# A change to a kernel

A Trainium2 kernel in raw Bass. Each change is traced through the code before it is run; then its result is given, and at the end why.

## The inputs

From the reference program:

~~~python
kernel_name = 'mk_early_fusion_d1_tok_img1024_r4_bf4429'
~~~

The reference program's inputs, by name, type and shape:

~~~text
x: float32 [64, 3, 96, 96]
txt: float32 [64, 32, 256]
L0_tok_W: float32 [768, 256]
L0_tok_b: float32 [256]
L0_tok_class_token: float32 [1, 1, 256]
L0_tok_pos_emb: float32 [1, 37, 256]
L0_attn_W_Q: float32 [256, 256]
L0_attn_W_K: float32 [256, 256]
L0_attn_W_V: float32 [256, 256]
L0_attn_W_O: float32 [256, 256]
L0_ffn_w_gate: float32 [8, 256]
L0_ffn_w_in: float32 [8, 1024, 256]
L0_ffn_w_out: float32 [8, 256, 1024]
~~~

## The kernel

This version passes the check below. Parts that the changes do not touch are left out, as marked.

~~~python
from contextlib import ExitStack
import concourse.bass as bass
from concourse import mybir
ALU = mybir.AluOpType
ACT = mybir.ActivationFunctionType
AX_X = mybir.AxisListType.X
F32 = mybir.dt.float32
F32R = mybir.dt.float32r
BF16 = mybir.dt.bfloat16
U32 = mybir.dt.uint32
P = 128
B, CIN, IMG, PATCH = 64, 3, 96, 16
NPATCH = (IMG // PATCH) ** 2
TXT = 32
S = 1 + NPATCH + TXT
D, H, E, HID = 256, 16, 8, 1024
HD = D // H
DC = D // P
KP = CIN * PATCH * PATCH // P
JC = HID // P
EPS = 1e-5
TILES = (S + 1) // 2
PATCH_TILES = NPATCH // 2
XSLOT = 6
SP1 = S + 1
HC = H // DC
QUAD = 4
GS = 4
GT = GS * S
GROUPS = B // GS
STEPS = GS * DC
VW = 2 * HD + 2
NBIAS = S + 6
def after(engine, semaphore, value):
    if isinstance(value, int) and value <= 0:
        return
    engine.wait_ge(semaphore, value)
def fusion_block(nc, x_t, base, posb, sel, w_patch, w_qkv, w_o, w_g, w_in, w_out, ident_d, bias_l_d, bias_r_d,
                 head_mask_d, iota_d, out):
    ctx = ExitStack()
    with ctx:
        def sb(name, shape, dt=F32):
            return ctx.enter_context(nc.sbuf_tensor(name, shape, dt))
        def sem(name):
            return ctx.enter_context(nc.semaphore(name))
        hid = sb("hid", [P, TILES, D])
        feat = sb("feat", [P, DC, B, S])
        feat_flat = feat[:].rearrange("p c b t -> p c (b t)")
        feat_tb = feat[:].rearrange("p c b t -> p c t b")
# ... lines 50 to 65 left out
        gtmp = sb("gtmp", [P, 8, E])
        gidx = sb("gidx", [P, E], U32)
        psum = ctx.enter_context(nc.psum_tensor("psum", [P, 8, 512], F32))
# ... lines 69 to 87 left out
        ot_ready, me_ready, me_hi_done, me_done = sem("ot_ready"), sem("me_ready"), sem("me_hi_done"), sem("me_done")
        ot_done = sem("ot_done")
        kbd_ready = sem("kbd_ready")
        s_ready, max_done, shifted_ready = sem("s_ready"), sem("max_done"), sem("shifted_ready")
        probs_ready, pt_ready, pt_hi_done, pt_lo_done = (sem("probs_ready"), sem("pt_ready"), sem("pt_hi_done"),
                                                         sem("pt_lo_done"))
        pv_ready, otmp_ready, o_read, on_ready = sem("pv_ready"), sem("otmp_ready"), sem("o_read"), sem("on_ready")
        of_hi, of_lo = sem("of_hi"), sem("of_lo")
        wo_ready, mid_ready = sem("wo_ready"), sem("mid_ready")
        n2_ready, x2t_ready, x2_hi, x2_lo = sem("n2_ready"), sem("x2t_ready"), sem("x2_hi_done"), sem("x2_lo_done")
        g_ready, g_read, gd_ready, ge_ready, gates_ready = (sem("g_ready"), sem("g_read"), sem("gd_ready"),
                                                            sem("ge_ready"), sem("gates_ready"))
        moe_ready, moe_read = sem("moe_ready"), sem("moe_read")
        out_done = sem("out_done")
        early = ExitStack()
        xs = early.enter_context(nc.sbuf_tensor("xs", [P, XSLOT, KP, P], F32))
        wp = early.enter_context(nc.sbuf_tensor("wp", [P, KP, D], F32))
        posb_s = early.enter_context(nc.sbuf_tensor("posb_s", [3, TILES, D], F32))
        sel_s = early.enter_context(nc.sbuf_tensor("sel_s", [3, 2, P], F32))
        raw_qkv = early.enter_context(nc.sbuf_tensor("raw_qkv", [P, DC, 3 * D], F32))
        raw_o = early.enter_context(nc.sbuf_tensor("raw_o", [P, DC, D], F32))
        raw_g = early.enter_context(nc.sbuf_tensor("raw_g", [P, DC, E], F32))
        early.close()
        late = ExitStack()
        def lsb(name, shape, dt=F32):
            return late.enter_context(nc.sbuf_tensor(name, shape, dt))
        of_h, of_l = lsb("of_h", [P, 2, DC, P], F32R), lsb("of_l", [P, 2, DC, P], F32R)
        x2_h, x2_l = lsb("x2_h", [P, 2, DC, P], F32R), lsb("x2_l", [P, 2, DC, P], F32R)
        acc = lsb("acc", [P, 2, D])
        late.close()
        mid = ExitStack()
        def msb(name, shape, dt=F32):
            return mid.enter_context(nc.sbuf_tensor(name, shape, dt))
# ... lines 121 to 126 left out
        rowmax = msb("rowmax", [S, 2, HC])
        probs = msb("probs", [S, 2, HC * SP1])
# ... lines 129 to 135 left out
        PAIRS = TILES // 2
        PATCH_PAIRS = PATCH_TILES // 2
        LAST = TILES - 1
        def token_columns(view, pair, j):
            if isinstance(pair, int):
                tile = 2 * pair + j
                if tile == PATCH_TILES:
                    return view[:, :, 0:NPATCH + 2:NPATCH + 1, :]
                if tile == LAST:
                    return view[:, :, S - 1:S, :]
                first = 2 * tile + (1 if tile < PATCH_TILES else 0)
                return view[:, :, first:first + 2, :]
            raise ValueError(pair)
        def looped_columns(view, pair, j, patch):
            return view[:, :, bass.ds(pair * 4 + 2 * j + (1 if patch else 0), 2), :]
        def pairs(engine, step):
            step(0, lambda v, j: token_columns(v, 1, j))
            with engine.Fori(1, PATCH_PAIRS - 1) as n:
                step(n, lambda v, j: looped_columns(v, n + 1, j, True))
            step(PATCH_PAIRS - 1, lambda v, j: token_columns(v, PATCH_PAIRS, j))
            with engine.Fori(PATCH_PAIRS, PAIRS - 1) as n:
                step(n, lambda v, j: looped_columns(v, n + 1, j, False))
            step(PAIRS - 1, lambda v, j: token_columns(v, PAIRS, j))
        E_BANK, T_BANK = 0, XSLOT // 2
        ROUNDS = PATCH_TILES // XSLOT
        PB = XSLOT // 2
        def embed_bank(slot):
            return psum[:, E_BANK + slot, :].rearrange("p (j d) -> p j d", j=2)
        def turned_bank(slot):
            return psum[:, T_BANK + slot, :].rearrange("p (c j r) -> p c j r", c=DC, j=2)
        PT_BANK, O_BANK, M_BANK = 4, 6, 7
        M = psum[:, M_BANK, :]
        def last_bank_free(pe, g, kind, step, last_group=False):
# ... lines 169 to 188 left out
        def projected(pe, g, step):
            semaphore = (q_ready, k_ready, vt_ready, v_ready)[step // 2]
            pe.wait_ge(semaphore, g * 2 + (step % 2 + 1))
        def group_pairs(engine, group):
            with engine.Fori(0, (GROUPS - 2) // 2) as r:
                group(r * 2 + 1, 1, r)
                group(r * 2 + 2, 0, r + 1)
        def group_columns(g):
            if isinstance(g, int):
                return feat_flat[:, :, g * GT:(g + 1) * GT]
            return feat_flat[:, :, bass.ds(g * GT, GT)]
        def sample_columns(sample):
            if isinstance(sample, int):
                return feat_flat[:, :, sample * S:(sample + 1) * S]
            return feat_flat[:, :, bass.ds(sample * S, S)]
        def me_slice(t, e, half):
            if isinstance(e, int):
                return t[:, half, e, :]
            return t[:, half, bass.ds(e, 1), :].rearrange("p o d -> p (o d)")
        def pt_banks():
            return psum[0:S, PT_BANK:PT_BANK + 2, 0:QUAD * SP1].rearrange("p b (h q) -> p b h q", q=SP1)[:, :, :, 0:S]
        def o_bank():
            return psum[0:S, O_BANK, 0:HC * VW].rearrange("p (h v) -> p h v", v=VW)
        @block.sync
        def _(sp):
            sp.dma_start(wp[:], w_patch).then_inc(w_in_sem, 16)
            sp.dma_start(posb_s[:], posb).then_inc(w_in_sem, 16)
            sp.dma_start(sel_s[:], sel).then_inc(w_in_sem, 16)
            for n in range(XSLOT // 2):
                sp.dma_start(xs[:, 2 * n:2 * n + 2], x_t[2 * n:2 * n + 2].rearrange("i p c t -> p i c t")
                             ).then_inc(x_in[n], 16)
            sp.dma_start(ident[:], ident_d).then_inc(c_in, 16)
            sp.dma_start(head_mask[:], head_mask_d).then_inc(c_in, 16)
            sp.dma_start(iota[:], iota_d).then_inc(c_in, 16)
            sp.dma_start(bias_l[:], bias_l_d).then_inc(c_in, 16)
            sp.dma_start(bias_r[:], bias_r_d).then_inc(c_in, 16)
            with sp.Fori(1, PATCH_TILES // XSLOT) as r:
                for n in range(XSLOT // 2):
                    sp.wait_ge(emb_ready, r * PB + (n + 1 - PB))
                    sp.dma_start(xs[:, 2 * n:2 * n + 2],
                                 x_t[bass.ds(r * XSLOT + 2 * n, 2)].rearrange("i p c t -> p i c t")
                                 ).then_inc(x_in[n], 16)
            sp.dma_start(hid[:, PATCH_TILES:LAST, :], base[0:(LAST - PATCH_TILES) * P].rearrange(
                "(i p) d -> p i d", p=P)).then_inc(base_in, 16)
            sp.dma_start(hid[0:B, LAST, :], base[(LAST - PATCH_TILES) * P:]).then_inc(base_in, 16)
            sp.dma_start(raw_qkv[:], w_qkv).then_inc(wq_in, 16)
            sp.dma_start(raw_o[:], w_o).then_inc(wq_in, 16)
            sp.dma_start(raw_g[:], w_g).then_inc(wq_in, 16)
            sp.dma_start(win_s[:], w_in[0]).then_inc(exp_in, 16)
            sp.dma_start(wout_s[:], w_out[0]).then_inc(exp_in, 16)
            with sp.Fori(1, E) as e:
                sp.wait_ge(me_ready, e * 2)
                sp.dma_start(win_s[:], w_in[bass.ds(e, 1)].rearrange("e p j d -> p (e j) d")).then_inc(exp_in, 16)
                sp.dma_start(wout_s[:], w_out[bass.ds(e, 1)].rearrange("e p j d -> p (e j) d")).then_inc(exp_in, 16)
            def store(n, token_of):
                for j in range(2):
                    sp.wait_ge(moe_read, n * (2 * E) + E * (j + 1))
                    for u in range(2):
                        src = hid[B * u:B * u + B, bass.ds(n * 2 + j, 1), :].rearrange("b o d -> b (o d)")
                        sp.dma_start(out[:, token_of(j, u), :].rearrange("b o d -> b (o d)"), src
                                     ).then_inc(out_done, 16)
            with sp.Fori(0, PATCH_PAIRS) as n:
                store(n, lambda j, u: bass.ds(n * 4 + (2 * j + u + 1), 1))
            store(PATCH_PAIRS, lambda j, u: [slice(0, 1), slice(NPATCH + 1, NPATCH + 2)][u] if j == 0
                  else slice(2 * PATCH_TILES + 2 + u, 2 * PATCH_TILES + 3 + u))
            with sp.Fori(PATCH_PAIRS + 1, PAIRS) as n:
                store(n, lambda j, u: bass.ds(n * 4 + (2 * j + u), 1))
            sp.wait_ge(moe_read, E * TILES)
            sp.dma_start(out[:, S - 1, :], hid[0:B, LAST, :]).then_inc(out_done, 16)
            sp.wait_ge(out_done, 16 * S)
        @block.tensor
        def _(pe):
            mm = nc.tensor.matmul
            def mm3(dst, l_hi, l_lo, r_hi, r_lo, start, stop):
                mm(dst, l_hi, r_hi, start=start, stop=False)
                mm(dst, l_lo, r_hi, start=False, stop=False)
                return mm(dst, l_hi, r_lo, start=False, stop=stop)
            def position(tile):
                if isinstance(tile, int):
                    return posb_s[:, tile, :]
                return posb_s[:, bass.ds(tile, 1), :].rearrange("p o d -> p (o d)")
# ... lines 270 to 320 left out
            def misc(g, step):
                if step < 3 * DC:
                    project(g, step)
                else:
                    turn_v(g, step - 3 * DC)
            def scores(par, step, s):
                c, sample = step % DC, step // DC
                pe.wait_ge(kbd_ready, s + 1)
                after(pe, shifted_ready, s - 1)
                for quad in range(HC // QUAD):
                    dst = psum[0:S, 2 * c + quad, 0:QUAD * SP1]
                    lhs = slice(sample * S, (sample + 1) * S)
                    hs = slice(quad * QUAD, (quad + 1) * QUAD)
                    b0 = (c * HC + quad * QUAD) * SP1
                    mm(dst, bias_l[:], bias_r[:, b0:b0 + QUAD * SP1], start=True, stop=False)
                    last = mm3(dst, qt_hi[:, par, c, lhs], qt_lo[:, par, c, lhs],
                               kbd_hi[:, c, hs, :].rearrange("p h k -> p (h k)"),
                               kbd_lo[:, c, hs, :].rearrange("p h k -> p (h k)"), False, True)
                last.then_inc(s_ready, 1)
            def turn_probs(step, s):
                c = step % DC
                pe.wait_ge(probs_ready, s + 1)
                after(pe, pt_lo_done, s)
                for h in range(HC):
# ... lines 345 to 369 left out
            def group(g, par, e, last_group=False):
                for step in range(STEPS):
                    s = g * STEPS + step
                    nxt = (step + 1) % STEPS
                    if not (last_group and step == STEPS - 1):
                        if nxt == 0:
                            pe.wait_ge(q_ready, g * DC + 2 * DC)
                        scores(par if nxt else 1 - par, nxt, s + 1)
                    turn_probs(step, s)
                    if step % 2 and not (isinstance(g, int) and g == 0 and step == 1):
                        last_bank_free(pe, g, "out", step, last_group)
                        turn_out(g * GS + (step // 2 - 1))
                    if not (isinstance(g, int) and g == 0 and step == 0):
                        weigh(par if step else 1 - par, (step - 1) % STEPS, s - 1)
                    if step == 2:
                        last_bank_free(pe, g, "expert", step, last_group)
                        expert(e, par)
                    if not last_group:
                        last_bank_free(pe, g, "proj", step)
                        misc(g + 1, step)
                    if step == 0:
                        pe.wait_ge(v_ready, g * 2 + 2)
# ... lines 392 to 427 left out
                               wg_hi[:, c, :], wg_lo[:, c, :], c == 0, c == DC - 1)
                last.then_inc(g_ready, 1)
            def experts(i, j, e2, rows=P):
                after(pe, moe_read, i * E + (2 * e2 + 2 - E))
                for c in range(DC):
                    last = mm3(psum[0:rows, e2, :], x2_h[:, j, c, 0:rows], x2_l[:, j, c, 0:rows],
                               me_hi[:, c, 2 * e2:2 * e2 + 2, :].rearrange("p e d -> p (e d)"),
                               me_lo[:, c, 2 * e2:2 * e2 + 2, :].rearrange("p e d -> p (e d)"),
                               c == 0, c == DC - 1)
                last.then_inc(moe_ready, 1)
            def tile3(i, j, rows=P, next_rows=P):
                if next_rows:
                    out_projection(i + 1, 1 - j, next_rows)
                experts(i, j, 0, rows)
                experts(i, j, 1, rows)
                if next_rows:
                    turn_mid(i + 1, 1 - j, next_rows)
                experts(i, j, 2, rows)
                if next_rows:
                    gate(i + 1, 1 - j, next_rows)
                experts(i, j, 3, rows)
            def pair3(n, columns):
                last_pair = isinstance(n, int) and n == PAIRS - 1
                tile3(n * 2, 0)
                tile3(n * 2 + 1, 1, next_rows=B if last_pair else P)
# ... lines 453 to 458 left out
        def _(act):
            nc.scalar.preload_act_table_set("natural_log_exp_and_others")
            def copy(dst, src, scale=1.0):
                return nc.scalar.activation(dst, src, ACT.Copy, scale=scale)
            def guess(n, j=0, width=2, rows=P):
                act.wait_ge(var_ready, n + 1)
                v, lg, g = (root[0:rows, k, j:j + width] for k in range(3))
                nc.scalar.activation(lg, v, ACT.Ln).then_inc(log_ready, 1)
                act.wait_ge(log_ready, n + 1)
                nc.scalar.activation(g, lg, ACT.Exp, scale=-0.5).then_inc(guess_ready, 1)
            def embedded(n, slot):
                act.wait_ge(emb_ready, n + 1)
                copy(hid[:, bass.ds(n * 2, 2), :], embed_bank(slot)).then_inc(emb_read, 1)
            def turned(n, slot, dst):
                act.wait_ge(normed_used, n + 1)
                copy(dst, turned_bank(slot).rearrange("p c j (t b) -> p c (j t) b", b=B)).then_inc(feat_ready, 1)
            def patch_columns(n):
                return feat_tb[:, :, bass.ds(n * 4 + 1, 4), :]
# ... lines 477 to 502 left out
            def split(g):
                after(act, proj_ready, g * STEPS + (3 * DC - STEPS))
                copy(xg_hi[:], group_columns(g)).then_inc(xs_hi, 1)
            def misc(g, par, step):
                if step < 2 * DC:
                    act.wait_ge(proj_ready, g * STEPS + (step + 1))
                    if step < DC:
                        copy(qt_hi[:, par, step, :], M[:, 0:GT], HD ** -0.5).then_inc(proj_hi, 1)
                    else:
                        copy(kt_hi[:, par, step - DC, :, 0:S], M[:, 0:GT].rearrange("p (s t) -> p s t", s=GS)).then_inc(proj_hi, 1)
                elif step < 3 * DC:
                    act.wait_ge(proj_ready, g * STEPS + (step + 1))
                    copy(vt[:, step - 2 * DC, :], M[:, 0:GT]).then_inc(vt_ready, 1)
                else:
                    act.wait_ge(proj_ready, g * STEPS + (step + 1))
                    half = step - 3 * DC
                    copy(v2[:, par, 2 * half:2 * half + 2, :, 0:HD],
                         M[0:S, :].rearrange("p (s h d) -> p s h d", s=2, h=H)).then_inc(proj_hi, 1)
            def exponentials(step, s):
                c = step % DC
                act.wait_ge(shifted_ready, s + 1)
                nc.scalar.activation(probs[:, c, :], probs[:, c, :], ACT.Exp).then_inc(probs_ready, 1)
            def probs_hi(step, s):
                c = step % DC
                act.wait_ge(pt_ready, s + 1)
                after(act, pv_ready, s - 1)
                copy(pt_hi[:, c, :, 0:S].rearrange("p (b h) q -> p b h q", b=2), pt_banks()).then_inc(pt_hi_done, 1)
            def out_low(s):
                act.wait_ge(pv_ready, s + 1)
                after(act, o_read, s)
                copy(otmp[:], o_bank()[:, :, HD:2 * HD]).then_inc(otmp_ready, 1)
            def out_turned(sample):
                act.wait_ge(ot_ready, sample + 1)
                copy(sample_columns(sample), M[:, 0:DC * S].rearrange("p (c t) -> p c t", c=DC)
                     ).then_inc(ot_done, 1)
            def expert(g, e, par):
                act.wait_ge(me_ready, g + 1)
                copy(me_slice(me_hi, e, par), M[:, 0:D]).then_inc(me_hi_done, 1)
            def group(g, par, e, last_group=False):
                for step in range(STEPS):
                    s = g * STEPS + step
                    if step == 0 and not last_group:
                        split(g + 1)
                    probs_hi(step, s)
                    if not (last_group and step == STEPS - 1):
                        exponentials((step + 1) % STEPS, s + 1)
                    if step % 2 and not (isinstance(g, int) and g == 0 and step == 1):
                        out_turned(g * GS + (step // 2 - 1))
                    if not (isinstance(g, int) and g == 0 and step == 0):
                        out_low(s - 1)
                    if step == 2:
                        expert(g, e, par)
                    if not last_group:
                        misc(g + 1, 1 - par, step)
            act.wait_ge(feat_ready, PAIRS + 1)
            act.wait_ge(w_lo_ready, 3)
            act.wait_ge(pads_ready, 3)
# ... lines 560 to 567 left out
            out_turned(B - 1)
            def spread(i, j, src):
                after(act, wo_ready, i - 1)
                copy(of_h[:, j].rearrange("p c (t b) -> p c t b", b=B)[:, :, 0:src.shape[2], :], src
                     ).then_inc(of_hi, 1)
            def mid_hi(i, j, rows=P):
                act.wait_ge(x2t_ready, i + 1)
                after(act, moe_ready, i * 4 - 4)
                copy(x2_h[:, j, :, 0:rows], psum[:, 5, 0:D].rearrange("p (c r) -> p c r", c=DC)[:, :, 0:rows]
                     ).then_inc(x2_hi, 1)
            def gate_exp(i, rows=P):
                act.wait_ge(gd_ready, i + 1)
                nc.scalar.activation(gtmp[0:rows, 2, 1:2], gtmp[0:rows, 2, 0:1], ACT.Exp).then_inc(ge_ready, 1)
            def prepare(i, j, rows=P):
                guess(i + (PAIRS + 1), j, 1, rows)
                mid_hi(i, j, rows)
                gate_exp(i, rows)
            def pair3(n, columns):
                last_pair = isinstance(n, int) and n == PAIRS - 1
                spread(n * 2 + 2, 0, columns(feat_tb, 0))
                prepare(n * 2 + 1, 1)
                if not last_pair:
                    spread(n * 2 + 3, 1, columns(feat_tb, 1))
                prepare(n * 2 + 2, 0, B if last_pair else P)
            act.wait_ge(me_done, GROUPS)
            act.wait_ge(ot_done, B)
            for j in range(2):
                spread(j, j, token_columns(feat_tb, 0, j))
            prepare(0, 0)
            pairs(act, pair3)
        @block.gpsimd
        def _(pool):
            pool.wait_ge(feat_ready, PAIRS + 1)
            pool.wait_ge(w_lo_ready, 3)
            nc.gpsimd.memset(kt_hi[:, :, :, :, S:SP1].bitcast(F32), 0.0).then_inc(pads_ready, 1)
            nc.gpsimd.memset(kt_lo[:, :, :, :, S:SP1].bitcast(F32), 0.0).then_inc(pads_ready, 1)
            nc.gpsimd.memset(v2[:, :, :, :, 2 * HD:VW].bitcast(F32), 1.0).then_inc(pads_ready, 1)
            pool.wait_ge(pads_ready, 3)
            pool.wait_ge(c_in, 80)
            def spread_keys(g, par, step, s):
                c, sample = step % DC, step // DC
                if sample == 0:
                    pool.wait_ge(k_ready, g * DC + DC)
                after(pool, s_ready, s - 1)
                mask = head_mask[:].rearrange("p (h o) -> p h o", o=1).to_broadcast([P, HC, SP1])
                for dst, src in ((kbd_hi, kt_hi), (kbd_lo, kt_lo)):
                    k = src[:, par, c, sample, :].rearrange("p (o k) -> p o k", o=1).to_broadcast([P, HC, SP1])
                    last = nc.gpsimd.tensor_tensor(out=dst[:, c], in0=k, in1=mask, op=ALU.mult)
                last.then_inc(kbd_ready, 1)
            def group(g, par, e, last_group=False):
                for step in range(STEPS):
                    later = (step + 2) % STEPS
                    s = g * STEPS + step + 2
                    if step + 2 < STEPS:
                        spread_keys(g, par, later, s)
                    elif not last_group:
                        spread_keys(g + 1, 1 - par, later, s)
            spread_keys(0, 0, 0, 0)
            spread_keys(0, 0, 1, 1)
            group(0, 0, 0)
            group_pairs(pool, group)
            group(GROUPS - 1, 1, E - 1, last_group=True)
        @block.vector
        def _(dve):
            tt = nc.vector.tensor_tensor
            def hid_tile(n, j, rows=P):
                if isinstance(n, int):
                    return hid[0:rows, 2 * n + j, :]
                return hid[0:rows, bass.ds(n * 2 + j, 1), :].rearrange("p o d -> p (o d)")
            def moments(stats_ready, count, total, tiles):
                for j, r, source in tiles:
                    last = nc.vector.bn_stats(stats[0:r, j, :], source)
                last.then_inc(stats_ready, 1)
                dve.wait_ge(c_in, 80)
                dve.wait_ge(stats_ready, count)
                for j, r, source in tiles:
                    last = nc.vector.bn_aggr(mv[0:r, j, :], stats[0:r, j, :])
                last.then_inc(aggr_ready, 1)
                dve.wait_ge(aggr_ready, total + 1)
                j0, r = tiles[0][0], tiles[0][1]
                nc.vector.tensor_scalar_add(root[0:r, 0, j0:j0 + len(tiles)], mv[0:r, j0:j0 + len(tiles), 1], EPS
                                            ).then_inc(var_ready, 1)
# ... lines 650 to 672 left out
            def class_rows():
                dve.wait_ge(emb_ready, PATCH_PAIRS + 1)
                tt(out=hid_tile(PATCH_PAIRS, 0, B), in0=embed_bank(0)[0:B, 0, :], in1=hid_tile(PATCH_PAIRS, 0, B),
                   op=ALU.add).then_inc(emb_read, 1)
            def split_weights():
                dve.wait_ge(w_hi_ready, 3)
                for lo, raw, hi in ((wqkv_lo, raw_qkv, wqkv_hi), (wo_lo, raw_o, wo_hi), (wg_lo, raw_g, wg_hi)):
                    tt(out=lo[:], in0=raw[:], in1=hi[:], op=ALU.subtract).then_inc(w_lo_ready, 1)
# ... lines 681 to 690 left out
            def split(g):
                dve.wait_ge(xs_hi, g + 1)
                tt(out=xg_lo[:], in0=group_columns(g), in1=xg_hi[:], op=ALU.subtract).then_inc(xs_lo, 1)
            def misc(g, par, step):
                if step < DC:
                    dve.wait_ge(proj_hi, g * 6 + (step + 1))
                    nc.vector.scalar_tensor_tensor(out=qt_lo[:, par, step, :], in0=M[:, 0:GT], scalar=HD ** -0.5,
                                                   in1=qt_hi[:, par, step, :], op0=ALU.mult, op1=ALU.subtract
                                                   ).then_inc(q_ready, 1)
                    return "q"
                if step < 2 * DC:
                    dve.wait_ge(proj_hi, g * 6 + (step + 1))
                    tt(out=kt_lo[:, par, step - DC, :, 0:S], in0=M[:, 0:GT].rearrange("p (s t) -> p s t", s=GS),
                       in1=kt_hi[:, par, step - DC, :, 0:S], op=ALU.subtract).then_inc(k_ready, 1)
                elif step >= 3 * DC:
                    half = step - 3 * DC
                    dve.wait_ge(proj_hi, g * 6 + (2 * DC + half + 1))
                    tt(out=v2[:, par, 2 * half:2 * half + 2, :, HD:2 * HD],
                       in0=M[0:S, :].rearrange("p (s h d) -> p s h d", s=2, h=H),
                       in1=v2[:, par, 2 * half:2 * half + 2, :, 0:HD], op=ALU.subtract).then_inc(v_ready, 1)
            def shift(step, s):
                c = step % DC
                dve.wait_ge(s_ready, s + 1)
                sc = psum[0:S, 2 * c:2 * c + 2, 0:QUAD * SP1].rearrange("p b (h k) -> p b h k", k=SP1)
                mx = rowmax[:, c, :].rearrange("p (b h) -> p b h", b=2)
                nc.vector.tensor_reduce(out=mx, in_=sc[:, :, :, 0:S], op=ALU.max, axis=AX_X).then_inc(max_done, 1)
                dve.wait_ge(max_done, s + 1)
                after(dve, pt_ready, s - 1)
                tt(out=probs[:, c, :].rearrange("p (b h k) -> p b h k", b=2, k=SP1), in0=sc,
                   in1=mx.rearrange("p b (h o) -> p b h o", o=1).to_broadcast([S, 2, QUAD, SP1]),
                   op=ALU.subtract).then_inc(shifted_ready, 1)
            def probs_lo(step, s):
                c = step % DC
                dve.wait_ge(pt_hi_done, s + 1)
                tt(out=pt_lo[:, c, :, 0:S].rearrange("p (b h) q -> p b h q", b=2), in0=pt_banks(),
                   in1=pt_hi[:, c, :, 0:S].rearrange("p (b h) q -> p b h q", b=2), op=ALU.subtract
                   ).then_inc(pt_lo_done, 1)
            def normalise(step, s, sample_turned):
                c = step % DC
                dve.wait_ge(otmp_ready, s + 1)
                after(dve, on_ready, s)
                nc.vector.reciprocal(rden[:, c, :], o_bank()[:, :, 2 * HD])
                tt(out=osum[:], in0=o_bank()[:, :, 0:HD], in1=otmp[:], op=ALU.add).then_inc(o_read, 1)
                dve.wait_ge(o_read, s + 1)
                if sample_turned is not None:
                    after(dve, ot_ready, sample_turned)
                tt(out=o_nat[:, c * P:(c + 1) * P].rearrange("p (h d) -> p h d", h=HC), in0=osum[:],
                   in1=rden[:, c, :].rearrange("p (h o) -> p h o", o=1).to_broadcast([S, HC, HD]), op=ALU.mult
                   ).then_inc(on_ready, 1)
# ... lines 740 to 743 left out
            def group(g, par, e, last_group=False):
                for step in range(STEPS):
                    s = g * STEPS + step
                    if step == 0 and not last_group:
                        split(g + 1)
                    if not (last_group and step == STEPS - 1):
                        shift((step + 1) % STEPS, s + 1)
                    probs_lo(step, s)
                    if not (isinstance(g, int) and g == 0 and step == 0):
                        normalise((step - 1) % STEPS, s - 1, g * GS + (step - 1) // 2)
                    if step == 2:
                        expert(g, e, par)
                    if not last_group:
                        misc(g + 1, 1 - par, step)
            split(0)
            for step in range(STEPS):
                misc(0, 0, step)
            shift(0, 0)
            group(0, 0, 0)
            group_pairs(dve, group)
            group(GROUPS - 1, 1, E - 1, last_group=True)
            normalise(STEPS - 1, GROUPS * STEPS - 1, B - 1)
            def spread(i, j, src):
                dve.wait_ge(of_hi, i + 1)
                r = src.shape[2]
                tt(out=of_l[:, j].rearrange("p c (t b) -> p c t b", b=B)[:, :, 0:r, :], in0=src,
                   in1=of_h[:, j].rearrange("p c (t b) -> p c t b", b=B)[:, :, 0:r, :], op=ALU.subtract
                   ).then_inc(of_lo, 1)
            base_chain = 3 * (PAIRS + 1)
            def middle(i, j, tile, rows=P):
                dve.wait_ge(wo_ready, i + 1)
                after(dve, moe_read, i * E - E)
                tt(out=acc[0:rows, j, :], in0=psum[0:rows, 4, 0:D], in1=tile, op=ALU.add).then_inc(mid_ready, 1)
                dve.wait_ge(mid_ready, i + 1)
                moments(stats3, i + 1, i + (PAIRS + 1), [(j, rows, acc[0:rows, j, :])])
            def norm2(i, j, rows=P):
                normalised(i * CH + base_chain, i + (PAIRS + 1), [(j, rows, acc[0:rows, j, :])], lambda: None,
                           n2_ready)
            CH = 9
            def mid_lo(i, j, rows=P):
                dve.wait_ge(x2_hi, i + 1)
                view = psum[:, 5, 0:D].rearrange("p (c r) -> p c r", c=DC)[:, :, 0:rows]
                tt(out=x2_l[:, j, :, 0:rows], in0=view, in1=x2_h[:, j, :, 0:rows], op=ALU.subtract
                   ).then_inc(x2_lo, 1)
            def gates(i, j, rows=P):
                r = slice(0, rows)
                chain = i * CH + base_chain
                n = [3]
                def link(ins):
                    n[0] += 1
                    ins.then_inc(dve_chain, 1)
                    dve.wait_ge(dve_chain, chain + n[0])
                dve.wait_ge(g_ready, i + 1)
                nc.vector.tensor_copy(gtmp[r, 0, :], psum[r, 6, 0:E]).then_inc(g_read, 1)
                dve.wait_ge(c_in, 80)
                dve.wait_ge(g_read, i + 1)
                link(nc.vector.max(gtmp[r, 1, :], gtmp[r, 0, :]))
                tt(out=gtmp[r, 2, 0:1], in0=gtmp[r, 1, 1:2], in1=gtmp[r, 1, 0:1], op=ALU.subtract
                   ).then_inc(gd_ready, 1)
                link(nc.vector.max_index(gidx[r, :], gtmp[r, 1, :], gtmp[r, 0, :]))
                nc.vector.tensor_copy(gtmp[r, 3, 0:2], gidx[r, 0:2])
                dve.wait_ge(ge_ready, i + 1)
                link(nc.vector.tensor_scalar_add(gtmp[r, 4, 0:1], gtmp[r, 2, 1:2], 1.0))
                link(nc.vector.reciprocal(gtmp[r, 4, 1:2], gtmp[r, 4, 0:1]))
                tt(out=gtmp[r, 4, 2:3], in0=gtmp[r, 2, 1:2], in1=gtmp[r, 4, 1:2], op=ALU.mult)
                link(nc.vector.tensor_scalar(gtmp[r, 5, :], iota[r, :], gtmp[r, 3, 0:1], gtmp[r, 4, 1:2],
                                             ALU.is_equal, ALU.mult))
                link(nc.vector.tensor_scalar(gtmp[r, 0, :], iota[r, :], gtmp[r, 3, 1:2], gtmp[r, 4, 2:3],
                                             ALU.is_equal, ALU.mult))
                tt(out=gtmp[r, 6 + j, :], in0=gtmp[r, 5, :], in1=gtmp[r, 0, :], op=ALU.add).then_inc(gates_ready, 1)
            def combine(i, j, tile, experts, rows=P):
                for e in experts:
                    if e % 2 == 0:
                        dve.wait_ge(moe_ready, i * 4 + (e // 2 + 1))
                    if e == 0:
                        dve.wait_ge(gates_ready, i + 1)
                    else:
                        dve.wait_ge(moe_read, i * E + e)
                    nc.vector.scalar_tensor_tensor(out=acc[0:rows, j, :] if e < E - 1 else tile,
                                                   in0=psum[0:rows, e // 2, (e % 2) * D:(e % 2 + 1) * D],
                                                   scalar=gtmp[0:rows, 6 + j, e:e + 1], in1=acc[0:rows, j, :],
                                                   op0=ALU.mult, op1=ALU.add).then_inc(moe_read, 1)
            def tile3(n, j, rows=P, next_rows=P, ahead=None):
                i = n * 2 + j
                tile = hid_tile(n, j, rows)
                if ahead is not None:
                    spread(i + 2, j, ahead)
                if next_rows:
                    middle(i + 1, 1 - j, hid_tile(n + j, 1 - j, next_rows), next_rows)
                combine(i, j, tile, (0, 1), rows)
                if next_rows:
                    norm2(i + 1, 1 - j, next_rows)
                combine(i, j, tile, (2, 3), rows)
                if next_rows:
                    mid_lo(i + 1, 1 - j, next_rows)
                combine(i, j, tile, (4, 5), rows)
                if next_rows:
                    gates(i + 1, 1 - j, next_rows)
                combine(i, j, tile, (6, 7), rows)
            def pair3(n, columns):
                last_pair = isinstance(n, int) and n == PAIRS - 1
                tile3(n, 0, ahead=columns(feat_tb, 0))
                tile3(n, 1, next_rows=B if last_pair else P, ahead=None if last_pair else columns(feat_tb, 1))
            for j in range(2):
                spread(j, j, token_columns(feat_tb, 0, j))
            middle(0, 0, hid_tile(0, 0))
            norm2(0, 0)
            mid_lo(0, 0)
# ... lines 852 to 869 left out
    for n, part in enumerate(parts(slopes)):
        left[S + n] = q
        right[S + n] = -part[:, None]
    for n, part in enumerate(parts(slopes[:, None] * k.astype(np.float32)[None, :])):
# ... lines 874 to 883 left out
def kernel(x, txt, L0_tok_W, L0_tok_b, L0_tok_class_token, L0_tok_pos_emb, L0_attn_W_Q, L0_attn_W_K, L0_attn_W_V,
# ... lines 885 to 896 left out
    rows = np.zeros((2 * TILES, D), pos.dtype)
    rows[:NPATCH], rows[NPATCH] = pos[1:], pos[0]
    bias = np.broadcast_to(np.asarray(L0_tok_b).reshape(1, 1, D), (1, TILES, D))
    posb = np.concatenate([rows.reshape(TILES, 2, D).transpose(1, 0, 2), bias], axis=0)
    def by_row(w):
        return np.ascontiguousarray(w.reshape(-1, P, w.shape[1]).transpose(1, 0, 2))
# ... lines 903 to 917 left out
    for name in order:
        a = np.ascontiguousarray(inputs[name])
        arrays[f"in_{name}"] = a
        aps.append(nc.dram_tensor(f"in_{name}", a.shape, mb.dt.from_np(a.dtype), kind="ExternalInput").ap())
    out = nc.dram_tensor("out", (B, S, D), F32, kind="ExternalOutput").ap()
# ... lines 923 to 926 left out
~~~

## The check

Each version is built for the chip and then run in the instruction-level simulator with its race detector on. The run must end, and the outputs must be finite and agree with the reference within bounds. A version can fail by a data race, a semaphore race, a deadlock, NaN or inf, wrong values, a read of memory that it has not written, or a refusal by the build. The simulator fills memory that was never written with NaN and refuses most reads of bytes that still belong to an earlier tile.

## Change 1, to the kernel above

~~~diff
--- before.py
+++ after.py
@@ -31,6 +31,7 @@
 STEPS = GS * DC
 VW = 2 * HD + 2
 NBIAS = S + 6
+DVE_E = 4
 def after(engine, semaphore, value):
     if isinstance(value, int) and value <= 0:
         return
@@ -88,7 +89,7 @@
         ot_ready, me_ready, me_hi_done, me_done = sem("ot_ready"), sem("me_ready"), sem("me_hi_done"), sem("me_done")
         ot_done = sem("ot_done")
         kbd_ready = sem("kbd_ready")
-        s_ready, max_done, shifted_ready = sem("s_ready"), sem("max_done"), sem("shifted_ready")
+        s_ready, max_done = sem("s_ready"), sem("max_done")
         probs_ready, pt_ready, pt_hi_done, pt_lo_done = (sem("probs_ready"), sem("pt_ready"), sem("pt_hi_done"),
                                                          sem("pt_lo_done"))
         pv_ready, otmp_ready, o_read, on_ready = sem("pv_ready"), sem("otmp_ready"), sem("o_read"), sem("on_ready")
@@ -98,6 +99,7 @@
         g_ready, g_read, gd_ready, ge_ready, gates_ready = (sem("g_ready"), sem("g_read"), sem("gd_ready"),
                                                             sem("ge_ready"), sem("gates_ready"))
         moe_ready, moe_read = sem("moe_ready"), sem("moe_read")
+        scaled_ready, part_ready, sum_ready = sem("scaled_ready"), sem("part_ready"), sem("sum_ready")
         out_done = sem("out_done")
         early = ExitStack()
         xs = early.enter_context(nc.sbuf_tensor("xs", [P, XSLOT, KP, P], F32))
@@ -114,6 +116,8 @@
         of_h, of_l = lsb("of_h", [P, 2, DC, P], F32R), lsb("of_l", [P, 2, DC, P], F32R)
         x2_h, x2_l = lsb("x2_h", [P, 2, DC, P], F32R), lsb("x2_l", [P, 2, DC, P], F32R)
         acc = lsb("acc", [P, 2, D])
+        scaled = lsb("scaled", [P, E - DVE_E, D])
+        part = lsb("part", [P, 2, D])
         late.close()
         mid = ExitStack()
         def msb(name, shape, dt=F32):
@@ -209,6 +213,10 @@
             return psum[0:S, PT_BANK:PT_BANK + 2, 0:QUAD * SP1].rearrange("p b (h q) -> p b h q", q=SP1)[:, :, :, 0:S]
         def o_bank():
             return psum[0:S, O_BANK, 0:HC * VW].rearrange("p (h v) -> p h v", v=VW)
+        def hid_tile(n, j, rows=P):
+            if isinstance(n, int):
+                return hid[0:rows, 2 * n + j, :]
+            return hid[0:rows, bass.ds(n * 2 + j, 1), :].rearrange("p o d -> p (o d)")
         @block.sync
         def _(sp):
             sp.dma_start(wp[:], w_patch).then_inc(w_in_sem, 16)
@@ -242,7 +250,7 @@
                 sp.dma_start(wout_s[:], w_out[bass.ds(e, 1)].rearrange("e p j d -> p (e j) d")).then_inc(exp_in, 16)
             def store(n, token_of):
                 for j in range(2):
-                    sp.wait_ge(moe_read, n * (2 * E) + E * (j + 1))
+                    sp.wait_ge(sum_ready, n * 2 + (j + 1))
                     for u in range(2):
                         src = hid[B * u:B * u + B, bass.ds(n * 2 + j, 1), :].rearrange("b o d -> b (o d)")
                         sp.dma_start(out[:, token_of(j, u), :].rearrange("b o d -> b (o d)"), src
@@ -253,7 +261,7 @@
                   else slice(2 * PATCH_TILES + 2 + u, 2 * PATCH_TILES + 3 + u))
             with sp.Fori(PATCH_PAIRS + 1, PAIRS) as n:
                 store(n, lambda j, u: bass.ds(n * 4 + (2 * j + u), 1))
-            sp.wait_ge(moe_read, E * TILES)
+            sp.wait_ge(sum_ready, TILES)
             sp.dma_start(out[:, S - 1, :], hid[0:B, LAST, :]).then_inc(out_done, 16)
             sp.wait_ge(out_done, 16 * S)
         @block.tensor
@@ -326,7 +334,7 @@
             def scores(par, step, s):
                 c, sample = step % DC, step // DC
                 pe.wait_ge(kbd_ready, s + 1)
-                after(pe, shifted_ready, s - 1)
+                after(pe, probs_ready, s - 1)
                 for quad in range(HC // QUAD):
                     dst = psum[0:S, 2 * c + quad, 0:QUAD * SP1]
                     lhs = slice(sample * S, (sample + 1) * S)
@@ -428,7 +436,10 @@
                                wg_hi[:, c, :], wg_lo[:, c, :], c == 0, c == DC - 1)
                 last.then_inc(g_ready, 1)
             def experts(i, j, e2, rows=P):
-                after(pe, moe_read, i * E + (2 * e2 + 2 - E))
+                if 2 * e2 < DVE_E:
+                    after(pe, moe_read, i * DVE_E + (2 * e2 + 2 - DVE_E))
+                else:
+                    after(pe, scaled_ready, i * (E - DVE_E) + (2 * e2 + 2 - E))
                 for c in range(DC):
                     last = mm3(psum[0:rows, e2, :], x2_h[:, j, c, 0:rows], x2_l[:, j, c, 0:rows],
                                me_hi[:, c, 2 * e2:2 * e2 + 2, :].rearrange("p e d -> p (e d)"),
@@ -520,8 +531,14 @@
                          M[0:S, :].rearrange("p (s h d) -> p s h d", s=2, h=H)).then_inc(proj_hi, 1)
             def exponentials(step, s):
                 c = step % DC
-                act.wait_ge(shifted_ready, s + 1)
-                nc.scalar.activation(probs[:, c, :], probs[:, c, :], ACT.Exp).then_inc(probs_ready, 1)
+                act.wait_ge(max_done, s + 1)
+                after(act, pt_ready, s - 1)
+                for h in range(HC):
+                    k0 = (h % QUAD) * SP1
+                    last = nc.scalar.activation(probs[:, c, h * SP1:h * SP1 + S],
+                                                psum[0:S, 2 * c + h // QUAD, k0:k0 + S], ACT.Exp,
+                                                bias=rowmax[:, c, h:h + 1])
+                last.then_inc(probs_ready, 1)
             def probs_hi(step, s):
                 c = step % DC
                 act.wait_ge(pt_ready, s + 1)
@@ -544,10 +561,10 @@
                     if step == 0 and not last_group:
                         split(g + 1)
                     probs_hi(step, s)
+                    if step % 2 and not (isinstance(g, int) and g == 0 and step == 1):
+                        out_turned(g * GS + (step // 2 - 1))
                     if not (last_group and step == STEPS - 1):
                         exponentials((step + 1) % STEPS, s + 1)
-                    if step % 2 and not (isinstance(g, int) and g == 0 and step == 1):
-                        out_turned(g * GS + (step // 2 - 1))
                     if not (isinstance(g, int) and g == 0 and step == 0):
                         out_low(s - 1)
                     if step == 2:
@@ -578,23 +595,37 @@
             def gate_exp(i, rows=P):
                 act.wait_ge(gd_ready, i + 1)
                 nc.scalar.activation(gtmp[0:rows, 2, 1:2], gtmp[0:rows, 2, 0:1], ACT.Exp).then_inc(ge_ready, 1)
-            def prepare(i, j, rows=P):
-                guess(i + (PAIRS + 1), j, 1, rows)
-                mid_hi(i, j, rows)
-                gate_exp(i, rows)
+            def scale(i, j, e2, rows=P):
+                act.wait_ge(moe_ready, i * 4 + (e2 + 1))
+                act.wait_ge(gates_ready, i + 1)
+                for e in (2 * e2, 2 * e2 + 1):
+                    after(act, part_ready, i * 3 - (0 if e == E - 1 else 1 if e == E - 2 else 2))
+                    nc.scalar.activation(scaled[0:rows, e - DVE_E, :],
+                                         psum[0:rows, e2, (e % 2) * D:(e % 2 + 1) * D], ACT.Copy,
+                                         scale=gtmp[0:rows, 6 + j, e:e + 1]).then_inc(scaled_ready, 1)
+            def tile3(i, j, rows=P, next_rows=P, ahead=None):
+                if ahead is not None:
+                    spread(i + 2, j, ahead)
+                if next_rows:
+                    guess(i + (PAIRS + 2), 1 - j, 1, next_rows)
+                    mid_hi(i + 1, 1 - j, next_rows)
+                scale(i, j, 2, rows)
+                if next_rows:
+                    gate_exp(i + 1, next_rows)
+                scale(i, j, 3, rows)
             def pair3(n, columns):
                 last_pair = isinstance(n, int) and n == PAIRS - 1
-                spread(n * 2 + 2, 0, columns(feat_tb, 0))
-                prepare(n * 2 + 1, 1)
-                if not last_pair:
-                    spread(n * 2 + 3, 1, columns(feat_tb, 1))
-                prepare(n * 2 + 2, 0, B if last_pair else P)
+                tile3(n * 2, 0, ahead=columns(feat_tb, 0))
+                tile3(n * 2 + 1, 1, next_rows=B if last_pair else P, ahead=None if last_pair else columns(feat_tb, 1))
             act.wait_ge(me_done, GROUPS)
             act.wait_ge(ot_done, B)
             for j in range(2):
                 spread(j, j, token_columns(feat_tb, 0, j))
-            prepare(0, 0)
+            guess(PAIRS + 1, 0, 1)
+            mid_hi(0, 0)
+            gate_exp(0)
             pairs(act, pair3)
+            tile3(LAST, 0, rows=B, next_rows=0)
         @block.gpsimd
         def _(pool):
             pool.wait_ge(feat_ready, PAIRS + 1)
@@ -627,13 +658,39 @@
             group(0, 0, 0)
             group_pairs(pool, group)
             group(GROUPS - 1, 1, E - 1, last_group=True)
+            def spread(i, j, src):
+                pool.wait_ge(of_hi, i + 1)
+                r = src.shape[2]
+                nc.gpsimd.tensor_tensor(out=of_l[:, j].rearrange("p c (t b) -> p c t b", b=B)[:, :, 0:r, :], in0=src,
+                                        in1=of_h[:, j].rearrange("p c (t b) -> p c t b", b=B)[:, :, 0:r, :],
+                                        op=ALU.subtract).then_inc(of_lo, 1)
+            def total(i, j, tile, rows=P):
+                p, q = part[0:rows, 0, :], part[0:rows, 1, :]
+                pool.wait_ge(scaled_ready, i * (E - DVE_E) + 2)
+                after(pool, sum_ready, i)
+                nc.gpsimd.tensor_tensor(out=p, in0=scaled[0:rows, 0, :], in1=scaled[0:rows, 1, :], op=ALU.add
+                                        ).then_inc(part_ready, 1)
+                pool.wait_ge(scaled_ready, i * (E - DVE_E) + 4)
+                nc.gpsimd.tensor_tensor(out=q, in0=scaled[0:rows, 2, :], in1=scaled[0:rows, 3, :], op=ALU.add
+                                        ).then_inc(part_ready, 1)
+                pool.wait_ge(part_ready, i * 3 + 2)
+                nc.gpsimd.tensor_tensor(out=p, in0=p, in1=q, op=ALU.add).then_inc(part_ready, 1)
+                pool.wait_ge(part_ready, i * 3 + 3)
+                pool.wait_ge(moe_read, i * DVE_E + DVE_E)
+                nc.gpsimd.tensor_tensor(out=tile, in0=p, in1=acc[0:rows, j, :], op=ALU.add).then_inc(sum_ready, 1)
+            def pair3(n, columns):
+                last_pair = isinstance(n, int) and n == PAIRS - 1
+                for j in range(2):
+                    if not (last_pair and j):
+                        spread(n * 2 + (2 + j), j, columns(feat_tb, j))
+                    total(n * 2 + j, j, hid_tile(n, j))
+            for j in range(2):
+                spread(j, j, token_columns(feat_tb, 0, j))
+            pairs(pool, pair3)
+            total(LAST, 0, hid_tile(PAIRS, 0, B), B)
         @block.vector
         def _(dve):
             tt = nc.vector.tensor_tensor
-            def hid_tile(n, j, rows=P):
-                if isinstance(n, int):
-                    return hid[0:rows, 2 * n + j, :]
-                return hid[0:rows, bass.ds(n * 2 + j, 1), :].rearrange("p o d -> p (o d)")
             def moments(stats_ready, count, total, tiles):
                 for j, r, source in tiles:
                     last = nc.vector.bn_stats(stats[0:r, j, :], source)
@@ -708,17 +765,14 @@
                     tt(out=v2[:, par, 2 * half:2 * half + 2, :, HD:2 * HD],
                        in0=M[0:S, :].rearrange("p (s h d) -> p s h d", s=2, h=H),
                        in1=v2[:, par, 2 * half:2 * half + 2, :, 0:HD], op=ALU.subtract).then_inc(v_ready, 1)
-            def shift(step, s):
+            def row_maxima(step, s):
                 c = step % DC
                 dve.wait_ge(s_ready, s + 1)
                 sc = psum[0:S, 2 * c:2 * c + 2, 0:QUAD * SP1].rearrange("p b (h k) -> p b h k", k=SP1)
                 mx = rowmax[:, c, :].rearrange("p (b h) -> p b h", b=2)
-                nc.vector.tensor_reduce(out=mx, in_=sc[:, :, :, 0:S], op=ALU.max, axis=AX_X).then_inc(max_done, 1)
-                dve.wait_ge(max_done, s + 1)
-                after(dve, pt_ready, s - 1)
-                tt(out=probs[:, c, :].rearrange("p (b h k) -> p b h k", b=2, k=SP1), in0=sc,
-                   in1=mx.rearrange("p b (h o) -> p b h o", o=1).to_broadcast([S, 2, QUAD, SP1]),
-                   op=ALU.subtract).then_inc(shifted_ready, 1)
+                after(dve, probs_ready, s - 1)
+                nc.vector.tensor_reduce(out=mx, in_=sc[:, :, :, 0:S], op=ALU.max, axis=AX_X, negate=True
+                                        ).then_inc(max_done, 1)
             def probs_lo(step, s):
                 c = step % DC
                 dve.wait_ge(pt_hi_done, s + 1)
@@ -747,7 +801,7 @@
                     if step == 0 and not last_group:
                         split(g + 1)
                     if not (last_group and step == STEPS - 1):
-                        shift((step + 1) % STEPS, s + 1)
+                        row_maxima((step + 1) % STEPS, s + 1)
                     probs_lo(step, s)
                     if not (isinstance(g, int) and g == 0 and step == 0):
                         normalise((step - 1) % STEPS, s - 1, g * GS + (step - 1) // 2)
@@ -758,21 +812,15 @@
             split(0)
             for step in range(STEPS):
                 misc(0, 0, step)
-            shift(0, 0)
+            row_maxima(0, 0)
             group(0, 0, 0)
             group_pairs(dve, group)
             group(GROUPS - 1, 1, E - 1, last_group=True)
             normalise(STEPS - 1, GROUPS * STEPS - 1, B - 1)
-            def spread(i, j, src):
-                dve.wait_ge(of_hi, i + 1)
-                r = src.shape[2]
-                tt(out=of_l[:, j].rearrange("p c (t b) -> p c t b", b=B)[:, :, 0:r, :], in0=src,
-                   in1=of_h[:, j].rearrange("p c (t b) -> p c t b", b=B)[:, :, 0:r, :], op=ALU.subtract
-                   ).then_inc(of_lo, 1)
             base_chain = 3 * (PAIRS + 1)
             def middle(i, j, tile, rows=P):
                 dve.wait_ge(wo_ready, i + 1)
-                after(dve, moe_read, i * E - E)
+                after(dve, sum_ready, i - 1)
                 tt(out=acc[0:rows, j, :], in0=psum[0:rows, 4, 0:D], in1=tile, op=ALU.add).then_inc(mid_ready, 1)
                 dve.wait_ge(mid_ready, i + 1)
                 moments(stats3, i + 1, i + (PAIRS + 1), [(j, rows, acc[0:rows, j, :])])
@@ -810,42 +858,33 @@
                                              ALU.is_equal, ALU.mult))
                 link(nc.vector.tensor_scalar(gtmp[r, 0, :], iota[r, :], gtmp[r, 3, 1:2], gtmp[r, 4, 2:3],
                                              ALU.is_equal, ALU.mult))
+                after(dve, scaled_ready, (i - 1) * (E - DVE_E))
                 tt(out=gtmp[r, 6 + j, :], in0=gtmp[r, 5, :], in1=gtmp[r, 0, :], op=ALU.add).then_inc(gates_ready, 1)
-            def combine(i, j, tile, experts, rows=P):
-                for e in experts:
-                    if e % 2 == 0:
-                        dve.wait_ge(moe_ready, i * 4 + (e // 2 + 1))
-                    if e == 0:
-                        dve.wait_ge(gates_ready, i + 1)
-                    else:
-                        dve.wait_ge(moe_read, i * E + e)
-                    nc.vector.scalar_tensor_tensor(out=acc[0:rows, j, :] if e < E - 1 else tile,
-                                                   in0=psum[0:rows, e // 2, (e % 2) * D:(e % 2 + 1) * D],
+            def combine(i, j, e2, rows=P):
+                dve.wait_ge(moe_ready, i * 4 + (e2 + 1))
+                dve.wait_ge(gates_ready, i + 1)
+                for e in (2 * e2, 2 * e2 + 1):
+                    if e:
+                        dve.wait_ge(moe_read, i * DVE_E + e)
+                    nc.vector.scalar_tensor_tensor(out=acc[0:rows, j, :],
+                                                   in0=psum[0:rows, e2, (e % 2) * D:(e % 2 + 1) * D],
                                                    scalar=gtmp[0:rows, 6 + j, e:e + 1], in1=acc[0:rows, j, :],
                                                    op0=ALU.mult, op1=ALU.add).then_inc(moe_read, 1)
-            def tile3(n, j, rows=P, next_rows=P, ahead=None):
+            def tile3(n, j, rows=P, next_rows=P):
                 i = n * 2 + j
-                tile = hid_tile(n, j, rows)
-                if ahead is not None:
-                    spread(i + 2, j, ahead)
                 if next_rows:
                     middle(i + 1, 1 - j, hid_tile(n + j, 1 - j, next_rows), next_rows)
-                combine(i, j, tile, (0, 1), rows)
+                combine(i, j, 0, rows)
                 if next_rows:
                     norm2(i + 1, 1 - j, next_rows)
-                combine(i, j, tile, (2, 3), rows)
+                combine(i, j, 1, rows)
                 if next_rows:
                     mid_lo(i + 1, 1 - j, next_rows)
-                combine(i, j, tile, (4, 5), rows)
-                if next_rows:
                     gates(i + 1, 1 - j, next_rows)
-                combine(i, j, tile, (6, 7), rows)
             def pair3(n, columns):
-                last_pair = isinstance(n, int) and n == PAIRS - 1
-                tile3(n, 0, ahead=columns(feat_tb, 0))
-                tile3(n, 1, next_rows=B if last_pair else P, ahead=None if last_pair else columns(feat_tb, 1))
-            for j in range(2):
-                spread(j, j, token_columns(feat_tb, 0, j))
+                tile3(n, 0)
+                tile3(n, 1, next_rows=B if isinstance(n, int) and n == PAIRS - 1 else P)
+            dve.wait_ge(ot_done, B)
             middle(0, 0, hid_tile(0, 0))
             norm2(0, 0)
             mid_lo(0, 0)
~~~

### Trace

1. The hunks in order.
 - `DVE_E = 4` is new. `shifted_ready` goes; `scaled_ready`, `part_ready`, `sum_ready` arrive.
 - `late` gains `scaled` [P,4,256] (4 KiB per partition) and `part` [P,2,256] (2 KiB).
 - `hid_tile` moves to the shared scope.
 - Stores wait on `sum_ready`, not `moe_read`.
 - `scores` waits on `probs_ready`.
 - `experts` waits on `moe_read` for banks 0-1 and on `scaled_ready` for banks 2-3.
 - `exponentials` reads PSUM per head with `bias=rowmax`. In ACT's `group`, `out_turned` now precedes it.
 - ACT's third phase gains `scale` and a new `tile3`.
 - Pool gains `spread` (`of_l`), `total` and a pair loop.
 - DVE: `shift` becomes `row_maxima`, `spread` goes, `combine` covers experts 0-3, `middle` waits on `sum_ready`, and `gates` waits on `scaled_ready`.

2. Score banks. `scores(s)` writes banks 2c and 2c+1, last used by s-2. `after(pe, probs_ready, s - 1)` means that exponentials 0..s-2 are done. For s=2 it waits for 1, the exponential of step 0. The DVE maximum of step s-2 precedes that, because ACT does `act.wait_ge(max_done, s + 1)`. DVE and ACT therefore never touch the same score bank at once. Only the last of eight activations increments; the Trainium skill's PSUM page states that the ScalarE queue is strict FIFO, and the eight write disjoint columns.

3. `rowmax` and `probs`. Does `row_maxima(s)` overwrite a maximum still being read? `after(dve, probs_ready, s - 1)` puts it after exponential s-2, the last reader of `rowmax[:, c]`. `after(act, pt_ready, s - 1)` holds the write of `probs[:, c]` until `turn_probs(s-2)` is done. The removed `shift` carried exactly that `pt_ready` wait, and it has moved to ACT. `negate=True` stores -max, and Exp with that bias gives exp(x-max). Head h maps to bank `2 * c + h // QUAD` and offset `(h % QUAD) * SP1`, matching the `(b h)` order of `mx`. The bias is [69,1] fp32 in SBUF, on the same partitions as the input.

4. Column S of each head in `probs`. Before, all SP1=70 columns were written; now only 0..68 are. Does `turn_probs` read column 69? Its matmul lines are left out. The printed consumer `pt_banks()` takes `psum[0:S, ...]` and queries `0:S`, so only 69 key rows are consumed. The printed lines show no use of the seventieth; this stays a residual risk.

5. Moving `out_turned` before `exponentials(s+1)`: is there a cycle? At odd step s, PE issues `scores(s+1)` (needs `probs_ready` ≥ s, that is exponential s-1, done two ACT steps earlier), then `turn_probs(s)`, then `turn_out`. That output belongs to steps s-3 and s-2, normalised by DVE in step s-1 at the latest. None of those needs exponential s+1. `last_bank_free` is left out. On DVE, `row_maxima(s+1)` needs `scores(s+1)` and exponential s-1, both available. The printed waits contain no cycle.

6. Entry to phase three. `late` shares its address range with `mid`. Is Pool's first write to `of_l` ordered after the last `mid` reader? It waits for `of_hi` ≥ 1. ACT increments that after `act.wait_ge(me_done, GROUPS)` and `act.wait_ge(ot_done, B)`. `ot_done` = 64 follows the turn of sample 63, which needs the last normalisation. DVE lost its `of_hi` wait along with `spread`, but `dve.wait_ge(ot_done, B)` was added before it writes `acc`. `scaled` is written after `moe_ready` and `part` after `scaled_ready`, later still.

7. Pool `spread`. For i≥2, ACT's spread waits for `wo_ready` ≥ i-1, so projection i-2 has finished with slot j of both halves; Pool follows through `of_hi`. PAIRS=17, LAST=34: trip n=0 handles tiles 2 and 3; n=16 handles tile 34 with r=1 and skips j=1. All operands are SBUF, so the ban on GpSimd access to PSUM in the Trainium skill's PSUM page is respected.

8. `scale` counts, four per tile. For i=1: experts 4 and 5 need `part_ready` ≥ 1 (first sum of tile 0, which read slots 0 and 1); expert 6 needs 2; expert 7 needs 3. Each covers its slot's reader. For i=34 the values are 100, 101 and 102, against three increments per tile (102 after tile 33). `moe_ready` waits are 4i+3 and 4i+4, matching the third and fourth `experts` calls. The scale operand `gtmp[..., 6 + j, e]` is guarded by `gates_ready` ≥ i+1. The skill's ScalarE page allows per-partition scale pointers; Copy with such a pointer is not shown failing.

9. Bank reuse in `experts`. For i=1, e2=0 waits for `moe_read` ≥ 2 and e2=1 for 4; e2=2 waits for `scaled_ready` ≥ 2 and e2=3 for 4. Each equals the prior tile's reads of that bank. DVE owns reads of banks 0-1, ACT of 2-3, so no bank is shared by the readers.

10. `total`. At i=0 it needs `scaled_ready` 2, then 4, then `part_ready` 2, then 3, then `moe_read` 4. At i=34 these are 138, 140, 104, 105, 140. `after(pool, sum_ready, i)` guards `part` against the previous final add. Writing `hid` tile i is safe: `middle(i)` read it before `combine` could complete. Stores see `sum_ready` 2n+j+1, and the last waits for 35.

11. `acc` and gates. `middle(i)` with `after(dve, sum_ready, i - 1)` means `total(i-2)` finished reading `acc[:, j]`. `gates(i)` rewrites `gtmp[:, 6 + j]`, last read by ACT for tile i-2; `(i - 1) * (E - DVE_E)` is the count through that tile. DVE's own reads of it precede in its chain, since `moe_read` was waited on. The links still number six, so CH=9 holds.

12. Cycle hunt in phase three at tile i.
 - DVE runs middle(i+1), combine 0, norm2, combine 1, mid_lo, gates(i+1).
 - PE runs projection(i+1), experts 0 and 1, turn_mid(i+1), experts 2, gate(i+1), experts 3.
 - ACT runs spread(i+2), guess, mid_hi(i+1), scale 2, gate_exp(i+1), scale 3.
 - `mid_hi(i+1)` needs turn_mid, which precedes experts 2. `gates` needs `ge_ready`, which follows scale 2, which needs experts 2, already past norm2.
 - Pool's total(i-1) precedes spread(i+2), and needs only work from the lists for tile i-1 and earlier. Projection(i+1) needs spread(i+1), issued before total(i-1).
 The chain runs forward. `guess(i + (PAIRS + 2), ...)` equals the old index for tile i+1.

13. Tail and space. ACT's `tile3(LAST, 0, rows=B, next_rows=0)` and Pool's `total(LAST, ...)` cover tile 34 at 64 rows; DVE's tail call is left out. `late` grows from 10 to 16 KiB, while `early`, based at the same place, already has 18 KiB in `xs` alone, so the peak does not grow.

14. Weighing. No step yields a definite fault. The riskiest new access is `scaled`, refilled by ACT while Pool sums; the line `after(act, part_ready, i * 3 - ...)` closes it. Leftover doubt is column 69 of `probs` in unseen lines and builder acceptance of `negate` and pointer scale. A pass is the forecast.

Verdict before the run: it passes the check (chance of passing: 80 in 100).

### Result

The version passed the check.

## Why change 1 passed

A near version failed with a data race:

~~~text
RaceCondition: Single-core race (core 0)
WRITE(part) without proper synchronization with prior op READ(part) which is Pool instruction #435, but this WRITE is only synchronized with Pool instructions through #434.
Prior Instruction I-4489 :  PL TensorTensor wait:S[moe_read]>=136 out=[dt.float32@hid_set+8448:[[8960, 128], [1, 256]]] in=[dt.float32@part_set:[[512, 128], [1, 256]], dt.float32@acc_set+256:[[512, 128], [1, 256]]] op=AluOpType.add  update:S[sum_ready]++1
[cut]
~~~

From that version to this one:

~~~diff
--- before.py
+++ after.py
@@ -668,4 +668,5 @@
                 p, q = part[0:rows, 0, :], part[0:rows, 1, :]
                 pool.wait_ge(scaled_ready, i * (E - DVE_E) + 2)
+                after(pool, sum_ready, i)
                 nc.gpsimd.tensor_tensor(out=p, in0=scaled[0:rows, 0, :], in1=scaled[0:rows, 1, :], op=ALU.add
                                         ).then_inc(part_ready, 1)
~~~

The easiest place to break is `part`, which has one buffer for all tiles. The last add of `total` reads `part[:, 0]` into `tile`, and the next tile's first add overwrites it.

At tile 34 the first add's other wait, `pool.wait_ge(scaled_ready, i * (E - DVE_E) + 2)`, does not cover that read. `scale` for tile 34 waits for `part_ready` up to 102, which is reached by tile 33's third add, and `middle(34)` waits only for `sum_ready` 33, that is tiles 0 to 32. Tile 33's final add is therefore outside every chain.

`after(pool, sum_ready, i)` closes it: tile 34 waits for 34.

The near version differs by this line alone. Its message names the reader: `S[moe_read]>=136` is 33·4+4, and `hid_set+8448` is 33·256. The writer's line is cut; likely it is tile 34's first add. The write is ordered only through #434, likely the third add.

The rule comes from the message: the checker wants a wait or an explicit drain even between two Pool instructions, when the later one writes what the earlier one reads. Both adds start at partition 0, so by the GPSIMD page each core reads and rewrites only its own partitions, in order. Harm on a chip from the missing line is unlikely, but not run.

The trace in hindsight. Step 10 decided it: "`after(pool, sum_ready, i)` guards `part` against the previous final add" is the pair that the near version's message concerns. Its values at tile 34 recount as 138, 140, 104, 105 and 140. Step 14 ranked `scaled` as the riskiest new access; the near run broke at `part` instead.

The result settles three doubts for the simulator and build: column 69 of `probs` does no harm, `negate=True` is accepted, and Copy takes a pointer scale. Steps 4 and 5 rested partly on left-out lines (`turn_probs`, `last_bank_free`), and step 13 on the left-out DVE tail.

To carry over. When a sum moves to Pool with one scratch buffer for all tiles, check that the next tile's first write is ordered after the last read, here by a wait for its semaphore; a wait for the inputs or for an earlier add may not cover it. The checker asks for this order even within Pool.
